# A change to a kernel

A Trainium2 kernel in raw Bass. Each change is traced through the code before it is run; then its result is given, and at the end why.

## The inputs

From the reference program:

~~~python
kernel_name = 'mk_cond_resid_d1_seqx_r4_12d635'
_drawn_inputs = setup_inputs
def setup_inputs(seed: int=0):
    np.random.seed(seed)
    _w = jnp.asarray
    def _rec_inputs():
        import jax
        import jax.numpy as jnp
        _rk = jax.random.key(seed)
        x = -7.109e-05 + 0.9999 * jax.random.normal(jax.random.fold_in(_rk, 1), (32, 64, 1024), jnp.float32)
        _lenS = 64 - jax.random.randint(jax.random.fold_in(_rk, 7), (32,), 0, max(1, 64 // 4) + 1, jnp.int32)
        _lenS2 = 64 - jax.random.randint(jax.random.fold_in(_rk, 8), (32,), 0, max(1, 64 // 4) + 1, jnp.int32)
        condB_scale = 0.000342416 + 0.0128191 * jax.random.normal(jax.random.fold_in(_rk, 11), (32,), jnp.float32)
        itok_Bx4096x4096_0_255 = jax.random.randint(jax.random.fold_in(_rk, 12), (32, 1024, 1024), 0, 64, jnp.int32)
        condB_wscale = jax.random.uniform(jax.random.fold_in(_rk, 13), (32,), jnp.float32, 0.0, 0.00091742)
        itok_Bx4096_0_255 = jax.random.randint(jax.random.fold_in(_rk, 15), (32, 1024), 0, 64, jnp.int32)
        condB_bscale = jax.random.uniform(jax.random.fold_in(_rk, 16), (32,), jnp.float32, 0.0, 0.000800939)
        return (x, condB_scale, itok_Bx4096x4096_0_255, condB_wscale, itok_Bx4096_0_255, condB_bscale, _lenS)
    x, condB_scale, itok_Bx4096x4096_0_255, condB_wscale, itok_Bx4096_0_255, condB_bscale, _lenS = _rec_inputs()
    def _L0_cond_setup():
        import jax, jax.numpy as jnp
        import numpy as np
        key = jax.random.key(seed)
        ks = jax.random.split(key, 10)
        N, OUT, IN = (8, 1024, 1024)
        B, S = (8, 512)
        return {'x': jax.random.normal(ks[0], (B, S, IN), dtype=jnp.float32), 'weight': jax.random.normal(ks[1], (OUT, IN), dtype=jnp.float32) * 0.02, 'bias': jax.random.normal(ks[2], (OUT,), dtype=jnp.float32) * 0.02, 'scale': jax.random.normal(ks[3], (N,), dtype=jnp.float32) * 0.01, 'wq': jax.random.randint(ks[4], (N, OUT, IN), 0, 64, dtype=jnp.int32), 'wscale': jax.random.uniform(ks[5], (N,), dtype=jnp.float32) * 0.001, 'wzp': jax.random.randint(ks[6], (N,), 0, 64, dtype=jnp.int32), 'bq': jax.random.randint(ks[7], (N, OUT), 0, 64, dtype=jnp.int32), 'bscale': jax.random.uniform(ks[8], (N,), dtype=jnp.float32) * 0.001, 'bzp': jax.random.randint(ks[9], (N,), 0, 64, dtype=jnp.int32)}
    _L0_cond_all = _L0_cond_setup()
    _L0_cond_in = {k: v for k, v in _L0_cond_all.items() if k in ('weight', 'bias')}
    del _L0_cond_all
    return {'x': x, 'condB_scale': condB_scale, 'itok_Bx4096x4096_0_255': itok_Bx4096x4096_0_255, 'condB_wscale': condB_wscale, 'itok_Bx4096_0_255': itok_Bx4096_0_255, 'condB_bscale': condB_bscale, '_lenS': _lenS, 'L0_cond_weight': _L0_cond_in['weight'], 'L0_cond_bias': _L0_cond_in['bias']}
def setup_inputs(seed=0):
    import zlib
    import numpy as np
    out = dict(_drawn_inputs(seed))
    spreads = {}
    factors = {'condB_scale': 38.424,
     'condB_wscale': 200.0,
     'condB_bscale': 200.0,
     'L0_cond_weight': 200.0,
     'L0_cond_bias': 200.0}
    for name, (base, spread) in spreads.items():
        noise = np.random.default_rng([zlib.crc32(name.encode()), seed]).standard_normal(out[name].shape)
        drawn = base * np.exp(spread * noise) if base else spread * noise
        out[name] = jnp.asarray(drawn.astype(out[name].dtype))
    for name, factor in factors.items():
        out[name] = (out[name] * factor).astype(out[name].dtype)
    return out
~~~

## The kernel

This version passes the check below.

~~~python
from contextlib import ExitStack
import concourse.bass as bass
from concourse import mybir
ALU = mybir.AluOpType
ACT = mybir.ActivationFunctionType
AX = mybir.AxisListType
F32 = mybir.dt.float32
I32 = mybir.dt.int32
P = 128
H = P // 2
F = 4
G = P // F
BANK = 512
RING = 5
X_TILE = 4
def cond_linear_residual(nc: bass.Bass, x, scale, wq, wscale, bq, bscale, zp, weight, bias, out):
    N, OUT, IN = wq.shape
    TOK = x.shape[0] * x.shape[1]
    KT = IN // P
    TT = TOK // P
    QT = BANK // P
    Q = TT // QT
    NB = OUT // P
    SLOT = 2 * IN
    NF = N // F
    UNITS = OUT // H
    PAIRS = Q // 2
    assert Q == 4 and N % F == 0 and TT % X_TILE == 0 and NF > RING and H == 2 * G
    x_rows = x.rearrange("b s k -> (b s) k").rearrange("(p t) k -> p t k", t=TT)
    out_rows = out.rearrange("b s o -> (b s) o").rearrange("(p t) o -> p t o", t=TT)
    ctx = ExitStack()
    with ctx:
        def sb(name, shape, dt=F32):
            return ctx.enter_context(nc.sbuf_tensor(name, shape, dt))
        def sem(name):
            return ctx.enter_context(nc.semaphore(name))
        ring = sb("ring", [P, RING, SLOT], I32)
        xT = sb("xT", [P, KT, TOK])
        W = sb("W", [P, 2, SLOT])
        stage = sb("stage", [P, SLOT])
        folded = sb("folded", [P, BANK])
        WT = sb("WT", [P, 2, KT, H])
        yT = sb("yT", [P, 2, BANK])
        y = sb("y", [P, TT, OUT])
        ident = sb("ident", [P, P])
        pick = sb("pick", [P, F, G])
        fold = sb("fold", [P, G])
        group = sb("group", [P, F])
        scale_all = sb("scale_all", [P, N])
        wscale_all = sb("wscale_all", [P, N])
        zp_all = sb("zp_all", [P, N], I32)
        coef = sb("coef", [P, N])
        coef_f = sb("coef_f", [P, NF])
        zp_terms = sb("zp_terms", [P, N])
        zp_sum = sb("zp_sum", [P, 1])
        bscale_col = sb("bscale_col", [N, 1])
        zp_col = sb("zp_col", [N, 1], I32)
        zp_colf = sb("zp_colf", [N, 1])
        b_coef = sb("b_coef", [N + 1, 1])
        b_col = sb("b_col", [P, UNITS])
        acc = ctx.enter_context(nc.psum_tensor("acc", [P, Q, BANK], F32))
        turn = ctx.enter_context(nc.psum_tensor("turn", [P, 4, BANK], F32))
        tile_loaded = [sem(f"tile_loaded{s}") for s in range(RING)]
        x_loaded = [sem(f"x_loaded{i}") for i in range(TT // X_TILE)]
        stage_loaded = sem("stage_loaded")
        coefs_loaded = sem("coefs_loaded")
        bias_loaded = sem("bias_loaded")
        stage_zeroed = sem("stage_zeroed")
        zeroed = sem("zeroed")
        picked = sem("picked")
        ident_ready = sem("ident_ready")
        resid_added = sem("resid_added")
        setup = sem("setup")
        coef_ready = sem("coef_ready")
        b_rows_ready = sem("b_rows_ready")
        b_done = sem("b_done")
        b_taken = sem("b_taken")
        x_turned = sem("x_turned")
        xT_ready = sem("xT_ready")
        summed = sem("summed")
        w_added = sem("w_added")
        w_folded = sem("w_folded")
        w_turned = sem("w_turned")
        half_folded = sem("half_folded")
        half_ready = sem("half_ready")
        WT_ready = sem("WT_ready")
        bank_done = sem("bank_done")
        yT_ready = sem("yT_ready")
        y_turned = sem("y_turned")
        banks_free = sem("banks_free")
        stored = sem("stored")
        block = ctx.enter_context(nc.Block())
        b_rows = W[0:N + 1, 1, 0:OUT]
        bq_rows = W[0:N, 1, OUT:2 * OUT].bitcast(I32)
        def x_turn(t):
            return turn[:, t % 2 * 2:t % 2 * 2 + 2, :].rearrange("p s f -> p (s f)")
        def y_bank(u, b):
            return y[:, 2 * b * QT:2 * (b + 1) * QT, u * H:(u + 1) * H].rearrange("p (h t) o -> p t h o", h=2)
        def bank(u, b):
            return u % 2 * PAIRS + b
        def as_bank(u, b):
            return acc[:, bank(u, b), :].rearrange("p (t h o) -> p t h o", h=2, o=H)
        def last_bank(q):
            return (bank(UNITS - 1, 0) + q) % Q
        def last_turned(q):
            return acc[:, last_bank(q), 0:BANK // 2].rearrange("p (t h o) -> p t h o", h=2, o=H)
        def last_y(q):
            return y[:, q * QT:(q + 1) * QT, OUT - H:OUT].rearrange("p (h t) o -> p t h o", h=2)
        def last_added(s):
            return turn[:, (UNITS - 1 + s) % 2, 0:BANK // 2]
        def last_folded(s):
            return folded[:, s * BANK // 2:(s + 1) * BANK // 2]
        def last_w_turned(s):
            return turn[:, 2 + (UNITS - 1 + s) % 2, 0:BANK // 2].rearrange("k (j r c) -> k j r c", r=2, c=G)
        def last_WT(s):
            return WT[:, (UNITS - 1) % 2, s * KT // 2:(s + 1) * KT // 2, :].rearrange("k j (c r) -> k j r c", r=2)
        def paired_rows(rows):
            return rows.rearrange("(c r) k -> c (r k)", r=2)
        @block.sync
        def _(sp):
            for i in range(TT // X_TILE):
                sp.dma_start(y[:, i * X_TILE:(i + 1) * X_TILE, :], x_rows[:, i * X_TILE:(i + 1) * X_TILE, :]
                             ).then_inc(x_loaded[i], 16)
            for t in range(UNITS * NF):
                u, i = t // NF, t % NF
                if t >= RING:
                    sp.wait_ge(summed, t - RING + 1)
                sp.dma_start(ring[:, t % RING, :],
                             wq[i:N:NF, u * H:(u + 1) * H, :].rearrange("a (c r) k -> c a (r k)", r=2)
                             ).then_inc(tile_loaded[t % RING], 16)
                if i == RING and u + 1 < UNITS:
                    sp.wait_ge(summed, u * NF + 1)
                    sp.dma_start(stage[0:P:F, :], paired_rows(weight[(u + 1) * H:(u + 2) * H, :])
                                 ).then_inc(stage_loaded, 16)
            sp.wait_ge(banks_free, (UNITS - 2) * PAIRS)
            sp.dma_start(out_rows[:, :, 0:(NB - 1) * P], y[:, :, 0:(NB - 1) * P]).then_inc(stored, 16)
            for q in range(Q):
                sp.wait_ge(banks_free, (UNITS - 1) * PAIRS + q + 1)
                sp.dma_start(out_rows[:, q * QT:(q + 1) * QT, (NB - 1) * P:],
                             y[:, q * QT:(q + 1) * QT, (NB - 1) * P:]).then_inc(stored, 16)
            sp.wait_ge(stored, 16 * (1 + Q))
        @block.gpsimd
        def _(pool):
            nc.gpsimd.memset(stage[:, :], 0.0).then_inc(stage_zeroed, 1)
            nc.gpsimd.memset(ident[:, :], 0.0).then_inc(zeroed, 1)
            nc.gpsimd.memset(pick[:, :, :], 0.0).then_inc(zeroed, 1)
            pool.wait_ge(zeroed, 2)
            nc.gpsimd.affine_select(out=ident[:, :], in_=ident[:, :], compare_op=ALU.not_equal, fill=1.0,
                                    base=0, pattern=[[-1, P]], channel_multiplier=1).then_inc(ident_ready, 1)
            for a in range(F):
                nc.gpsimd.affine_select(out=pick[:, a, :], in_=pick[:, a, :], compare_op=ALU.not_equal, fill=1.0,
                                        base=-a, pattern=[[-F, G]], channel_multiplier=1).then_inc(picked, 1)
            pool.wait_ge(picked, F)
            for u in range(UNITS):
                pool.wait_ge(stage_loaded, 16 * (u + 1))
                for r in range(2):
                    at = r * IN + u * H + r
                    diag = stage[:, at:at + H - 1:2]
                    nc.gpsimd.tensor_tensor(diag, diag, pick[:, 0, :], ALU.add).then_inc(resid_added, 1)
        @block.vector
        def _(dve):
            dve.wait_ge(picked, F)
            nc.vector.reduce_sum(fold[:, :], pick[:, :, :].rearrange("p a c -> p c a"), axis=AX.X).then_inc(setup, 1)
            nc.vector.reduce_sum(group[:, :], pick[:, :, :], axis=AX.X).then_inc(setup, 1)
            dve.wait_ge(coefs_loaded, 3 * 16)
            nc.vector.tensor_tensor(coef[:, :], scale_all[:, :], wscale_all[:, :], ALU.mult).then_inc(setup, 1)
            nc.vector.tensor_tensor(zp_terms[:, :], scale_all[:, :], zp_all[:, :], ALU.mult).then_inc(setup, 1)
            dve.wait_ge(setup, 4)
            nc.vector.tensor_scalar(coef_f[:, :], coef[:, 0:NF], group[:, 0:1], None, ALU.mult).then_inc(coef_ready, 1)
            nc.vector.reduce_sum(zp_sum[:, :], zp_terms[:, :], axis=AX.X).then_inc(setup, 1)
            for a in range(1, F):
                dve.wait_ge(coef_ready, a)
                nc.vector.scalar_tensor_tensor(
                    out=coef_f[:, :], in0=coef[:, a * NF:(a + 1) * NF], scalar=group[:, a:a + 1], in1=coef_f[:, :],
                    op0=ALU.mult, op1=ALU.add).then_inc(coef_ready, 1)
            dve.wait_ge(coef_ready, F)
            def bias_rows():
                dve.wait_ge(bias_loaded, 5 * 16)
                nc.vector.memset(b_coef[N:N + 1, :], 1.0).then_inc(b_rows_ready, 1)
                nc.vector.tensor_copy(zp_colf[:, :], zp_col[:, :]).then_inc(setup, 1)
                dve.wait_ge(setup, 6)
                nc.vector.tensor_scalar(b_rows[0:N, :], bq_rows[:, :], bscale_col[:, 0:1], zp_colf[:, 0:1],
                                        ALU.mult, ALU.add).then_inc(b_rows_ready, 1)
            for t in range(UNITS * NF):
                u, i = t // NF, t % NF
                part = W[:, u % 2, :]
                if i == 0:
                    dve.wait_ge(resid_added, 2 * (u + 1))
                    if u == 1:
                        dve.wait_ge(b_done, 1)
                    if u >= 2:
                        dve.wait_ge(w_added, u - 1)
                if t == RING - 1:
                    bias_rows()
                dve.wait_ge(tile_loaded[t % RING], 16 * (t // RING + 1))
                if i:
                    dve.wait_ge(summed, t)
                nc.vector.scalar_tensor_tensor(
                    out=part, in0=ring[:, t % RING, :], scalar=coef_f[:, i:i + 1],
                    in1=part if i else stage[:, :], op0=ALU.mult, op1=ALU.add).then_inc(summed, 1)
            dve.wait_ge(w_added, UNITS + 1)
            dve.wait_ge(setup, 6)
            nc.vector.tensor_scalar(last_folded(1), last_added(1), zp_sum[:, 0:1], None, ALU.add).then_inc(half_folded, 1)
            dve.wait_ge(w_turned, UNITS + 1)
            nc.vector.tensor_copy(last_WT(1), last_w_turned(1)).then_inc(half_ready, 1)
            for q in range(Q):
                dve.wait_ge(y_turned, (UNITS - 1) * PAIRS + q + 1)
                nc.vector.tensor_copy(last_y(q), last_turned(q)).then_inc(banks_free, 1)
        @block.tensor
        def _(pe):
            pe.wait_ge(ident_ready, 1)
            for t in range(TT):
                if t % X_TILE == 0:
                    pe.wait_ge(x_loaded[t // X_TILE], 16)
                if t >= 2:
                    pe.wait_ge(xT_ready, t - 1)
                for k in range(KT):
                    mm = nc.tensor.transpose(x_turn(t)[:, k * P:(k + 1) * P],
                                             y[:, t, k * P:(k + 1) * P], ident[:, :])
                mm.then_inc(x_turned, 1)
            pe.wait_ge(b_rows_ready, 2)
            for u in range(UNITS):
                for p0 in range(0, P, H):
                    mm = nc.tensor.matmul(acc[p0:p0 + H, 0, u:u + 1], b_rows[:, u * H:(u + 1) * H], b_coef[:, :],
                                          start=True, stop=True)
            mm.then_inc(b_done, 1)
            pe.wait_ge(xT_ready, TT)
            pe.wait_ge(setup, 1)
            def add_w(u):
                pe.wait_ge(summed, (u + 1) * NF)
                if u >= 2:
                    pe.wait_ge(w_folded, u - 1)
                for j in range(4):
                    rows = W[:, u % 2, j % 2 * IN:(j % 2 + 1) * IN].rearrange("p (m h k) -> p h m k", h=2, k=P)
                    mm = nc.tensor.matmul(turn[j * G:(j + 1) * G, u % 2, :], fold[:, :], rows[:, j // 2, :, :],
                                          start=True, stop=True)
                mm.then_inc(w_added, 1)
            def turn_w(u):
                pe.wait_ge(w_folded, u + 1)
                if u >= 2:
                    pe.wait_ge(WT_ready, u - 1)
                for m in range(KT // 2):
                    mm = nc.tensor.transpose(turn[:, 2 + u % 2, m * P:(m + 1) * P], folded[:, m * P:(m + 1) * P],
                                             ident[:, :])
                mm.then_inc(w_turned, 1)
            def turn_back(u, b):
                pe.wait_ge(yT_ready, u * PAIRS + b + 1)
                for t in range(QT):
                    mm = nc.tensor.transpose(acc[:, bank(u, b), t * P:(t + 1) * P], yT[:, b, t * P:(t + 1) * P],
                                             ident[:, :])
                mm.then_inc(y_turned, 1)
            def add_last():
                u = UNITS - 1
                pe.wait_ge(summed, UNITS * NF)
                for s in range(2):
                    pe.wait_ge(w_folded, u - s)
                    for j in range(4):
                        rows = W[:, u % 2, j % 2 * IN:(j % 2 + 1) * IN].rearrange("p (m h k) -> p h m k", h=2, k=P)
                        mm = nc.tensor.matmul(last_added(s)[j * G:(j + 1) * G, :], fold[:, :],
                                              rows[:, j // 2, 2 * s:2 * s + 2, :], start=True, stop=True)
                    mm.then_inc(w_added, 1)
            def turn_last():
                for s in range(2):
                    if s == 0:
                        pe.wait_ge(w_folded, UNITS)
                    else:
                        pe.wait_ge(half_folded, 1)
                    for m in range(2):
                        mm = nc.tensor.transpose(turn[:, 2 + (UNITS - 1 + s) % 2, m * P:(m + 1) * P],
                                                 last_folded(s)[:, m * P:(m + 1) * P], ident[:, :])
                    mm.then_inc(w_turned, 1)
            add_w(0)
            turn_w(0)
            pe.wait_ge(b_taken, 1)
            for u in range(UNITS - 1):
                pe.wait_ge(WT_ready, u + 1)
                for b in range(PAIRS):
                    if u >= 2:
                        pe.wait_ge(banks_free, (u - 2) * PAIRS + b + 1)
                    for k in range(KT):
                        for h in range(2):
                            at = (2 * b + h) * BANK
                            mm = nc.tensor.matmul(acc[h * H:(h + 1) * H, bank(u, b), :], WT[:, u % 2, k, :],
                                                  xT[:, k, at:at + BANK], start=(k == 0), stop=(k == KT - 1))
                    mm.then_inc(bank_done, 1)
                if u + 2 < UNITS:
                    add_w(u + 1)
                    turn_back(u, 0)
                    turn_w(u + 1)
                else:
                    add_last()
                    turn_back(u, 0)
                    turn_last()
                turn_back(u, 1)
            def back(q):
                pe.wait_ge(yT_ready, (UNITS - 1) * PAIRS + q + 1)
                for t in range(QT // 2):
                    mm = nc.tensor.transpose(acc[:, last_bank(q), t * P:(t + 1) * P],
                                             yT[:, q % 2, t * P:(t + 1) * P], ident[:, :])
                mm.then_inc(y_turned, 1)
            pe.wait_ge(WT_ready, UNITS)
            for q in range(Q):
                pe.wait_ge(banks_free, (UNITS - 3 if q < PAIRS else UNITS - 2) * PAIRS + q % PAIRS + 1)
                for k in range(KT):
                    if q == 0 and k == KT // 2:
                        pe.wait_ge(half_ready, 1)
                    for h in range(2):
                        at = q * BANK + h * (BANK // 2)
                        mm = nc.tensor.matmul(acc[h * H:(h + 1) * H, last_bank(q), 0:BANK // 2],
                                              WT[:, (UNITS - 1) % 2, k, :], xT[:, k, at:at + BANK // 2],
                                              start=(k == 0), stop=(k == KT - 1))
                mm.then_inc(bank_done, 1)
                if q:
                    back(q - 1)
            back(Q - 1)
        @block.scalar
        def _(act):
            def everywhere(v):
                return v.rearrange("(a n) -> a n", a=1).to_broadcast([P, N])
            def column(v):
                return v.rearrange("(n a) -> n a", a=1)
            act.dma_start(scale_all[:, :], everywhere(scale)).then_inc(coefs_loaded, 16)
            act.dma_start(wscale_all[:, :], everywhere(wscale)).then_inc(coefs_loaded, 16)
            act.dma_start(zp_all[:, :], everywhere(zp)).then_inc(coefs_loaded, 16)
            act.wait_ge(stage_zeroed, 1)
            act.dma_start(stage[0:P:F, :], paired_rows(weight[0:H, :])).then_inc(stage_loaded, 16)
            act.dma_start(b_coef[0:N, :], column(scale)).then_inc(bias_loaded, 16)
            act.dma_start(bscale_col[:, :], column(bscale)).then_inc(bias_loaded, 16)
            act.dma_start(zp_col[:, :], column(zp)).then_inc(bias_loaded, 16)
            act.dma_start(bq_rows[:, :], bq).then_inc(bias_loaded, 16)
            act.dma_start(b_rows[N:N + 1, :], bias.rearrange("(a n) -> a n", a=1)).then_inc(bias_loaded, 16)
            for t in range(TT):
                act.wait_ge(x_turned, t + 1)
                nc.scalar.copy(xT[:, :, t * P:(t + 1) * P],
                               x_turn(t).rearrange("k (j p) -> k j p", p=P)).then_inc(xT_ready, 1)
            act.wait_ge(b_done, 1)
            nc.scalar.copy(b_col[:, :], acc[:, 0, 0:UNITS]).then_inc(b_taken, 1)
            act.wait_ge(b_taken, 1)
            act.wait_ge(setup, 5)
            def take_folded(u):
                act.wait_ge(w_added, u + 1)
                if u:
                    act.wait_ge(w_turned, u)
                nc.scalar.activation(folded[:, :], turn[:, u % 2, :], ACT.Identity,
                                     bias=zp_sum[:, 0:1]).then_inc(w_folded, 1)
            def take_w(u):
                act.wait_ge(w_turned, u + 1)
                nc.scalar.copy(WT[:, u % 2, :, :].rearrange("k j (c r) -> k j r c", r=2),
                               turn[:, 2 + u % 2, :].rearrange("k (j r c) -> k j r c", r=2, c=G)).then_inc(WT_ready, 1)
            def take_product(u, b):
                act.wait_ge(bank_done, u * PAIRS + b + 1)
                nc.scalar.activation(yT[:, b, :], acc[:, bank(u, b), :], ACT.Identity,
                                     bias=b_col[:, u:u + 1]).then_inc(yT_ready, 1)
            def take_result(u, b):
                act.wait_ge(y_turned, u * PAIRS + b + 1)
                nc.scalar.copy(y_bank(u, b), as_bank(u, b)).then_inc(banks_free, 1)
            take_folded(0)
            take_w(0)
            for u in range(UNITS - 1):
                take_product(u, 0)
                take_product(u, 1)
                if u + 2 < UNITS:
                    take_folded(u + 1)
                    take_w(u + 1)
                else:
                    act.wait_ge(w_added, UNITS)
                    act.wait_ge(w_turned, UNITS - 1)
                    nc.scalar.activation(last_folded(0), last_added(0), ACT.Identity,
                                         bias=zp_sum[:, 0:1]).then_inc(w_folded, 1)
                    act.wait_ge(w_turned, UNITS)
                    nc.scalar.copy(last_WT(0), last_w_turned(0)).then_inc(WT_ready, 1)
                take_result(u, 0)
                take_result(u, 1)
            for q in range(Q):
                if q >= 2:
                    act.wait_ge(y_turned, (UNITS - 1) * PAIRS + q - 1)
                act.wait_ge(bank_done, (UNITS - 1) * PAIRS + q + 1)
                nc.scalar.activation(yT[:, q % 2, 0:BANK // 2], acc[:, last_bank(q), 0:BANK // 2], ACT.Identity,
                                     bias=b_col[:, UNITS - 1:UNITS]).then_inc(yT_ready, 1)
_INS = ['x', 'condB_scale', 'itok_Bx4096x4096_0_255', 'condB_wscale', 'itok_Bx4096_0_255', 'condB_bscale',
        '_lenS', 'L0_cond_weight', 'L0_cond_bias']
_OUTS = [((32, 64, 1024), 'float32')]
def kernel(**inputs):
    import numpy as _np
    import concourse.bacc as _bacc
    from concourse import mybir as _mybir
    from concourse.bass_utils import run_bass_kernel_spmd as _run
    nc = _bacc.Bacc("TRN2", target_bir_lowering=False, num_devices=1)
    arrays, args = {}, []
    for name in _INS:
        a = _np.ascontiguousarray(inputs[name])
        arrays[f"in_{name}_dram"] = a
        args.append(nc.dram_tensor(f"in_{name}_dram", a.shape, _mybir.dt.from_np(a.dtype), kind="ExternalInput").ap())
    for i, (shape, dtype) in enumerate(_OUTS):
        dt = _mybir.dt.from_np(_np.dtype(dtype))
        args.append(nc.dram_tensor(f"out_{i}_dram", shape, dt, kind="ExternalOutput").ap())
    cond_linear_residual(nc, *args)
    r = _run(nc, [arrays], core_ids=[0])
    got = tuple(r.results[0][f"out_{i}_dram"] for i in range(len(_OUTS)))
    return got[0]
~~~

## The check

Each version is built for the chip and then run in the instruction-level simulator with its race detector on. The run must end, and the outputs must be finite and agree with the reference within bounds. A version can fail by a data race, a semaphore race, a deadlock, NaN or inf, wrong values, a read of memory that it has not written, or a refusal by the build. The simulator fills memory that was never written with NaN and refuses most reads of bytes that still belong to an earlier tile.

## Change 1, to the kernel above

~~~diff
--- before.py
+++ after.py
@@ -8,10 +8,13 @@
 I32 = mybir.dt.int32
 P = 128
 H = P // 2
-F = 4
+R = 4
+F = P * R // H
 G = P // F
+C = 32
+S = C // G
 BANK = 512
-RING = 5
+RING = 3
 X_TILE = 4
 def cond_linear_residual(nc: bass.Bass, x, scale, wq, wscale, bq, bscale, zp, weight, bias, out):
     N, OUT, IN = wq.shape
@@ -21,11 +24,13 @@
     QT = BANK // P
     Q = TT // QT
     NB = OUT // P
-    SLOT = 2 * IN
+    SLOT = R * IN
+    W_PLACES = 1
+    LAST_STEPS = R // 2
     NF = N // F
     UNITS = OUT // H
     PAIRS = Q // 2
-    assert Q == 4 and N % F == 0 and TT % X_TILE == 0 and NF > RING and H == 2 * G
+    assert Q == 4 and N % F == 0 and TT % X_TILE == 0 and H == R * G and R % 2 == 0
     x_rows = x.rearrange("b s k -> (b s) k").rearrange("(p t) k -> p t k", t=TT)
     out_rows = out.rearrange("b s o -> (b s) o").rearrange("(p t) o -> p t o", t=TT)
     ctx = ExitStack()
@@ -36,15 +41,15 @@
             return ctx.enter_context(nc.semaphore(name))
         ring = sb("ring", [P, RING, SLOT], I32)
         xT = sb("xT", [P, KT, TOK])
-        W = sb("W", [P, 2, SLOT])
-        stage = sb("stage", [P, SLOT])
+        W = sb("W", [P, W_PLACES, SLOT])
+        wgt = sb("wgt", [H, IN])
         folded = sb("folded", [P, BANK])
-        WT = sb("WT", [P, 2, KT, H])
+        WT = sb("WT", [P, KT, H])
         yT = sb("yT", [P, 2, BANK])
         y = sb("y", [P, TT, OUT])
         ident = sb("ident", [P, P])
         pick = sb("pick", [P, F, G])
-        fold = sb("fold", [P, G])
+        fold = sb("fold", [P, S, C])
         group = sb("group", [P, F])
         scale_all = sb("scale_all", [P, N])
         wscale_all = sb("wscale_all", [P, N])
@@ -62,10 +67,9 @@
         turn = ctx.enter_context(nc.psum_tensor("turn", [P, 4, BANK], F32))
         tile_loaded = [sem(f"tile_loaded{s}") for s in range(RING)]
         x_loaded = [sem(f"x_loaded{i}") for i in range(TT // X_TILE)]
-        stage_loaded = sem("stage_loaded")
+        wgt_loaded = sem("wgt_loaded")
         coefs_loaded = sem("coefs_loaded")
         bias_loaded = sem("bias_loaded")
-        stage_zeroed = sem("stage_zeroed")
         zeroed = sem("zeroed")
         picked = sem("picked")
         ident_ready = sem("ident_ready")
@@ -90,8 +94,8 @@
         banks_free = sem("banks_free")
         stored = sem("stored")
         block = ctx.enter_context(nc.Block())
-        b_rows = W[0:N + 1, 1, 0:OUT]
-        bq_rows = W[0:N, 1, OUT:2 * OUT].bitcast(I32)
+        b_rows = yT[0:N + 1, :, :].rearrange("p s f -> p (s f)")
+        bq_rows = b_rows[0:N, :].bitcast(I32)
         def x_turn(t):
             return turn[:, t % 2 * 2:t % 2 * 2 + 2, :].rearrange("p s f -> p (s f)")
         def y_bank(u, b):
@@ -111,11 +115,15 @@
         def last_folded(s):
             return folded[:, s * BANK // 2:(s + 1) * BANK // 2]
         def last_w_turned(s):
-            return turn[:, 2 + (UNITS - 1 + s) % 2, 0:BANK // 2].rearrange("k (j r c) -> k j r c", r=2, c=G)
+            return turn[:, 2 + (UNITS - 1 + s) % 2, 0:BANK // 2].rearrange("k (j r c) -> k j r c", r=R, c=G)
         def last_WT(s):
-            return WT[:, (UNITS - 1) % 2, s * KT // 2:(s + 1) * KT // 2, :].rearrange("k j (c r) -> k j r c", r=2)
-        def paired_rows(rows):
-            return rows.rearrange("(c r) k -> c (r k)", r=2)
+            return WT[:, s * KT // 2:(s + 1) * KT // 2, :].rearrange("k j (c r) -> k j r c", r=R)
+        def unit_rows(u):
+            return weight[u * H:(u + 1) * H, :]
+        def every_other(rows, h):
+            return rows.rearrange("p (m h k) -> p h m k", h=2, k=P)[:, h, :, :]
+        def sums_of(u, r):
+            return W[:, u % W_PLACES, r * IN:(r + 1) * IN]
         @block.sync
         def _(sp):
             for i in range(TT // X_TILE):
@@ -125,13 +133,15 @@
                 u, i = t // NF, t % NF
                 if t >= RING:
                     sp.wait_ge(summed, t - RING + 1)
-                sp.dma_start(ring[:, t % RING, :],
-                             wq[i:N:NF, u * H:(u + 1) * H, :].rearrange("a (c r) k -> c a (r k)", r=2)
-                             ).then_inc(tile_loaded[t % RING], 16)
-                if i == RING and u + 1 < UNITS:
-                    sp.wait_ge(summed, u * NF + 1)
-                    sp.dma_start(stage[0:P:F, :], paired_rows(weight[(u + 1) * H:(u + 2) * H, :])
-                                 ).then_inc(stage_loaded, 16)
+                src = wq[i:N:NF, u * H:(u + 1) * H, :]
+                if t + 1 < UNITS * NF:
+                    sp.dma_start(ring[:, t % RING, :], src.rearrange("a (c r) k -> c a (r k)", r=R)
+                                 ).then_inc(tile_loaded[t % RING], 16)
+                else:
+                    for r in range(0, R, 2):
+                        sp.dma_start(ring[:, t % RING, r * IN:(r + 2) * IN],
+                                     src.rearrange("a (c h r) k -> h c a (r k)", h=R // 2, r=2)[r // 2, :, :, :]
+                                     ).then_inc(tile_loaded[t % RING], 16)
             sp.wait_ge(banks_free, (UNITS - 2) * PAIRS)
             sp.dma_start(out_rows[:, :, 0:(NB - 1) * P], y[:, :, 0:(NB - 1) * P]).then_inc(stored, 16)
             for q in range(Q):
@@ -141,31 +151,31 @@
             sp.wait_ge(stored, 16 * (1 + Q))
         @block.gpsimd
         def _(pool):
-            nc.gpsimd.memset(stage[:, :], 0.0).then_inc(stage_zeroed, 1)
             nc.gpsimd.memset(ident[:, :], 0.0).then_inc(zeroed, 1)
             nc.gpsimd.memset(pick[:, :, :], 0.0).then_inc(zeroed, 1)
-            pool.wait_ge(zeroed, 2)
+            nc.gpsimd.memset(fold[:, :, :], 0.0).then_inc(zeroed, 1)
+            pool.wait_ge(zeroed, 3)
             nc.gpsimd.affine_select(out=ident[:, :], in_=ident[:, :], compare_op=ALU.not_equal, fill=1.0,
                                     base=0, pattern=[[-1, P]], channel_multiplier=1).then_inc(ident_ready, 1)
             for a in range(F):
                 nc.gpsimd.affine_select(out=pick[:, a, :], in_=pick[:, a, :], compare_op=ALU.not_equal, fill=1.0,
                                         base=-a, pattern=[[-F, G]], channel_multiplier=1).then_inc(picked, 1)
-            pool.wait_ge(picked, F)
             for u in range(UNITS):
-                pool.wait_ge(stage_loaded, 16 * (u + 1))
-                for r in range(2):
-                    at = r * IN + u * H + r
-                    diag = stage[:, at:at + H - 1:2]
-                    nc.gpsimd.tensor_tensor(diag, diag, pick[:, 0, :], ALU.add).then_inc(resid_added, 1)
+                pool.wait_ge(wgt_loaded, 16 * (u + 1))
+                diag = wgt[:, u * H:(u + 1) * H]
+                nc.gpsimd.tensor_tensor(diag, diag, ident[0:H, 0:H], ALU.add).then_inc(resid_added, 1)
         @block.vector
         def _(dve):
             dve.wait_ge(picked, F)
-            nc.vector.reduce_sum(fold[:, :], pick[:, :, :].rearrange("p a c -> p c a"), axis=AX.X).then_inc(setup, 1)
+            dve.wait_ge(zeroed, 3)
+            for s in range(S):
+                nc.vector.reduce_sum(fold[:, s, s * G:(s + 1) * G], pick[:, :, :].rearrange("p a c -> p c a"),
+                                     axis=AX.X).then_inc(setup, 1)
             nc.vector.reduce_sum(group[:, :], pick[:, :, :], axis=AX.X).then_inc(setup, 1)
             dve.wait_ge(coefs_loaded, 3 * 16)
             nc.vector.tensor_tensor(coef[:, :], scale_all[:, :], wscale_all[:, :], ALU.mult).then_inc(setup, 1)
             nc.vector.tensor_tensor(zp_terms[:, :], scale_all[:, :], zp_all[:, :], ALU.mult).then_inc(setup, 1)
-            dve.wait_ge(setup, 4)
+            dve.wait_ge(setup, S + 3)
             nc.vector.tensor_scalar(coef_f[:, :], coef[:, 0:NF], group[:, 0:1], None, ALU.mult).then_inc(coef_ready, 1)
             nc.vector.reduce_sum(zp_sum[:, :], zp_terms[:, :], axis=AX.X).then_inc(setup, 1)
             for a in range(1, F):
@@ -178,28 +188,28 @@
                 dve.wait_ge(bias_loaded, 5 * 16)
                 nc.vector.memset(b_coef[N:N + 1, :], 1.0).then_inc(b_rows_ready, 1)
                 nc.vector.tensor_copy(zp_colf[:, :], zp_col[:, :]).then_inc(setup, 1)
-                dve.wait_ge(setup, 6)
+                dve.wait_ge(setup, S + 5)
                 nc.vector.tensor_scalar(b_rows[0:N, :], bq_rows[:, :], bscale_col[:, 0:1], zp_colf[:, 0:1],
                                         ALU.mult, ALU.add).then_inc(b_rows_ready, 1)
             for t in range(UNITS * NF):
                 u, i = t // NF, t % NF
-                part = W[:, u % 2, :]
-                if i == 0:
-                    dve.wait_ge(resid_added, 2 * (u + 1))
-                    if u == 1:
-                        dve.wait_ge(b_done, 1)
-                    if u >= 2:
-                        dve.wait_ge(w_added, u - 1)
+                if i == 0 and u >= W_PLACES:
+                    dve.wait_ge(w_added, u - W_PLACES + 1)
                 if t == RING - 1:
                     bias_rows()
-                dve.wait_ge(tile_loaded[t % RING], 16 * (t // RING + 1))
-                if i:
-                    dve.wait_ge(summed, t)
-                nc.vector.scalar_tensor_tensor(
-                    out=part, in0=ring[:, t % RING, :], scalar=coef_f[:, i:i + 1],
-                    in1=part if i else stage[:, :], op0=ALU.mult, op1=ALU.add).then_inc(summed, 1)
+                last = t + 1 == UNITS * NF
+                for r in range(0, R, 2) if last else [0]:
+                    cols = slice(r * IN, (r + 2) * IN) if last else slice(0, SLOT)
+                    part, ints = W[:, u % W_PLACES, cols], ring[:, t % RING, cols]
+                    dve.wait_ge(tile_loaded[t % RING], 16 * (t // RING + 1 + r // 2))
+                    if i == 0:
+                        nc.vector.tensor_scalar(part, ints, coef_f[:, i:i + 1], None, ALU.mult).then_inc(summed, 1)
+                    else:
+                        dve.wait_ge(summed, t)
+                        nc.vector.scalar_tensor_tensor(out=part, in0=ints, scalar=coef_f[:, i:i + 1], in1=part,
+                                                       op0=ALU.mult, op1=ALU.add).then_inc(summed, 1)
             dve.wait_ge(w_added, UNITS + 1)
-            dve.wait_ge(setup, 6)
+            dve.wait_ge(setup, S + 4)
             nc.vector.tensor_scalar(last_folded(1), last_added(1), zp_sum[:, 0:1], None, ALU.add).then_inc(half_folded, 1)
             dve.wait_ge(w_turned, UNITS + 1)
             nc.vector.tensor_copy(last_WT(1), last_w_turned(1)).then_inc(half_ready, 1)
@@ -225,16 +235,26 @@
                                           start=True, stop=True)
             mm.then_inc(b_done, 1)
             pe.wait_ge(xT_ready, TT)
-            pe.wait_ge(setup, 1)
+            pe.wait_ge(setup, S)
+            selected = [ident[0:H, 0:H].rearrange("p (c r) -> p r c", r=R)[:, e * S:(e + 1) * S, :] for e in range(2)]
+            def begin_add(u, to, m0, m1):
+                for j in range(4):
+                    nc.tensor.matmul(to[j * C:(j + 1) * C, :], selected[j % 2],
+                                     every_other(wgt[:, :], j // 2)[:, m0:m1, :], start=True, stop=False)
+            def add_groups(u, to, m0, m1):
+                for s in range(S):
+                    for j in range(4):
+                        mm = nc.tensor.matmul(to[j * C:(j + 1) * C, :], fold[:, s, :],
+                                              every_other(sums_of(u, j % 2 * S + s), j // 2)[:, m0:m1, :],
+                                              start=False, stop=(s == S - 1))
+                mm.then_inc(w_added, 1)
             def add_w(u):
-                pe.wait_ge(summed, (u + 1) * NF)
+                pe.wait_ge(resid_added, u + 1)
                 if u >= 2:
                     pe.wait_ge(w_folded, u - 1)
-                for j in range(4):
-                    rows = W[:, u % 2, j % 2 * IN:(j % 2 + 1) * IN].rearrange("p (m h k) -> p h m k", h=2, k=P)
-                    mm = nc.tensor.matmul(turn[j * G:(j + 1) * G, u % 2, :], fold[:, :], rows[:, j // 2, :, :],
-                                          start=True, stop=True)
-                mm.then_inc(w_added, 1)
+                begin_add(u, turn[:, u % 2, :], 0, KT // 2)
+                pe.wait_ge(summed, (u + 1) * NF)
+                add_groups(u, turn[:, u % 2, :], 0, KT // 2)
             def turn_w(u):
                 pe.wait_ge(w_folded, u + 1)
                 if u >= 2:
@@ -251,14 +271,17 @@
                 mm.then_inc(y_turned, 1)
             def add_last():
                 u = UNITS - 1
-                pe.wait_ge(summed, UNITS * NF)
-                for s in range(2):
-                    pe.wait_ge(w_folded, u - s)
-                    for j in range(4):
-                        rows = W[:, u % 2, j % 2 * IN:(j % 2 + 1) * IN].rearrange("p (m h k) -> p h m k", h=2, k=P)
-                        mm = nc.tensor.matmul(last_added(s)[j * G:(j + 1) * G, :], fold[:, :],
-                                              rows[:, j // 2, 2 * s:2 * s + 2, :], start=True, stop=True)
-                    mm.then_inc(w_added, 1)
+                pe.wait_ge(resid_added, UNITS)
+                pe.wait_ge(w_folded, u)
+                for h in range(2):
+                    begin_add(u, last_added(h), 2 * h, 2 * h + 2)
+                pe.wait_ge(summed, UNITS * NF + LAST_STEPS - 2)
+                pe.wait_ge(banks_free, (UNITS - 3) * PAIRS + 1)
+                for k in range(2):
+                    nc.tensor.matmul(acc[:, last_bank(0), :], xT[:, k, 0:P], xT[:, k, 0:BANK], start=True, stop=True)
+                pe.wait_ge(summed, UNITS * NF + LAST_STEPS - 1)
+                for h in range(2):
+                    add_groups(u, last_added(h), 2 * h, 2 * h + 2)
             def turn_last():
                 for s in range(2):
                     if s == 0:
@@ -280,7 +303,7 @@
                     for k in range(KT):
                         for h in range(2):
                             at = (2 * b + h) * BANK
-                            mm = nc.tensor.matmul(acc[h * H:(h + 1) * H, bank(u, b), :], WT[:, u % 2, k, :],
+                            mm = nc.tensor.matmul(acc[h * H:(h + 1) * H, bank(u, b), :], WT[:, k, :],
                                                   xT[:, k, at:at + BANK], start=(k == 0), stop=(k == KT - 1))
                     mm.then_inc(bank_done, 1)
                 if u + 2 < UNITS:
@@ -307,7 +330,7 @@
                     for h in range(2):
                         at = q * BANK + h * (BANK // 2)
                         mm = nc.tensor.matmul(acc[h * H:(h + 1) * H, last_bank(q), 0:BANK // 2],
-                                              WT[:, (UNITS - 1) % 2, k, :], xT[:, k, at:at + BANK // 2],
+                                              WT[:, k, :], xT[:, k, at:at + BANK // 2],
                                               start=(k == 0), stop=(k == KT - 1))
                 mm.then_inc(bank_done, 1)
                 if q:
@@ -322,8 +345,7 @@
             act.dma_start(scale_all[:, :], everywhere(scale)).then_inc(coefs_loaded, 16)
             act.dma_start(wscale_all[:, :], everywhere(wscale)).then_inc(coefs_loaded, 16)
             act.dma_start(zp_all[:, :], everywhere(zp)).then_inc(coefs_loaded, 16)
-            act.wait_ge(stage_zeroed, 1)
-            act.dma_start(stage[0:P:F, :], paired_rows(weight[0:H, :])).then_inc(stage_loaded, 16)
+            act.dma_start(wgt[:, :], unit_rows(0)).then_inc(wgt_loaded, 16)
             act.dma_start(b_coef[0:N, :], column(scale)).then_inc(bias_loaded, 16)
             act.dma_start(bscale_col[:, :], column(bscale)).then_inc(bias_loaded, 16)
             act.dma_start(zp_col[:, :], column(zp)).then_inc(bias_loaded, 16)
@@ -336,17 +358,18 @@
             act.wait_ge(b_done, 1)
             nc.scalar.copy(b_col[:, :], acc[:, 0, 0:UNITS]).then_inc(b_taken, 1)
             act.wait_ge(b_taken, 1)
-            act.wait_ge(setup, 5)
+            act.wait_ge(setup, S + 4)
             def take_folded(u):
                 act.wait_ge(w_added, u + 1)
                 if u:
                     act.wait_ge(w_turned, u)
                 nc.scalar.activation(folded[:, :], turn[:, u % 2, :], ACT.Identity,
                                      bias=zp_sum[:, 0:1]).then_inc(w_folded, 1)
+                act.dma_start(wgt[:, :], unit_rows(u + 1)).then_inc(wgt_loaded, 16)
             def take_w(u):
                 act.wait_ge(w_turned, u + 1)
-                nc.scalar.copy(WT[:, u % 2, :, :].rearrange("k j (c r) -> k j r c", r=2),
-                               turn[:, 2 + u % 2, :].rearrange("k (j r c) -> k j r c", r=2, c=G)).then_inc(WT_ready, 1)
+                nc.scalar.copy(WT[:, :, :].rearrange("k j (c r) -> k j r c", r=R),
+                               turn[:, 2 + u % 2, :].rearrange("k (j r c) -> k j r c", r=R, c=G)).then_inc(WT_ready, 1)
             def take_product(u, b):
                 act.wait_ge(bank_done, u * PAIRS + b + 1)
                 nc.scalar.activation(yT[:, b, :], acc[:, bank(u, b), :], ACT.Identity,
~~~

### Trace

1. The diff, in order.
   - Constants: R=4, F=8, G=16, C=32, S=2, RING=3. From these, SLOT=4096, NF=4, UNITS=16, PAIRS=2, W_PLACES=1 and LAST_STEPS=2.
   - Buffers: `W` has one place, `wgt` [64,1024] replaces `stage`, `WT` loses its second place, and `fold` becomes [128,2,32].
   - Semaphores: `wgt_loaded` replaces `stage_loaded`, and `stage_zeroed` goes.
   - `b_rows` and `bq_rows` move from `W` to `yT`.
   - SP: ring loads take four rows per partition. The last tile is split into two DMAs on one semaphore.
   - Pool: `fold` is zeroed, `pool.wait_ge(picked, F)` goes, and `ident` is added to `wgt`.
   - DVE: `setup` counts change, unit starts use `tensor_scalar`, and the last tile takes two steps.
   - PE: `begin_add`/`add_groups` accumulate in PSUM. `add_last` gains two filler matmuls.
   - ACT: it reloads `wgt` after each fold and writes the single `WT`.

2. Space, in bytes per partition. ring 49152, xT 65536, W 16384, wgt 4096, folded 2048, WT 2048, yT 4096 and y 65536 make 208896. The small tensors are ident 512, pick 512, fold 256, group 32, five [P,N] tensors 640, coef_f 16, five one-column tensors 20 and b_col 64, together 2052. The total is 210948. The Trainium skill gives about 208 KiB usable, so about 1,900 bytes remain. Rounding the few tiny tensors to 32 bytes adds under 200. It fits.

3. Do the rows and sums keep their meaning? Partition c*8+a of the ring holds rows c*4+r of batch i+4a. `pick` is 1 at p=8c+a, and `coef[:, a*NF:(a+1)*NF]` matches the batch. For block j, `fold[:, s, :]` puts row r=(j%2)*2+s at partition 32j+16s+c, and `selected[j%2]` orders the weight rows the same way. After the transpose the columns are (m, h, r, c), which is what `"k (j r c)"` with r=4, c=16 reads. The values are consistent.

4. Do the accumulation groups clear each other? Block j writes partitions 32j to 32j+31, exactly one quadrant, with `start=True` once. The Trainium skill (PSUM) says `first_mm` clears the bank over the quadrants written, so four blocks in one bank are independent. Both s passes then add. The last unit's halves use banks 1 and 0 of `turn`. Closed.

5. `yT` as bias scratch: DMAs write partitions 0..31 and 32, and DVE converts after `bias_loaded` 80. PE reads after `b_rows_ready` 2, and ACT writes `yT` only after `b_done`. Every byte is written before its read. The in-place conversion has equal element widths and identical addresses. Closed.

6. `setup`: fold gives 2, group 3, coef 4, zp_terms 5, zp_sum 6, zp_colf 7. The waits S=2, S+3=5, S+4=6 and S+5=7 each name the needed value. The `fold` memset is covered by `dve.wait_ge(zeroed, 3)`.

7. `wgt` reuse: ACT reloads unit u+1 after `w_added` u+1, whose increment sits on the last matmul of add u, and the PE completes in order. Pool waits for 16(u+1), and PE begins on `resid_added` u+1. The last reload is for unit 15. For `W`, unit 1 waits `w_added` 1 and unit 15 waits 15. For `WT`, `take_w(u+1)` waits for a transpose issued after the products of unit u. The last halves wait `w_turned` 16 and 17. No cycle appears: ACT reloads before the PE needs the next weights.

8. Pool reads `ident[0:H, 0:H]` after `affine_select` wrote it, and the removed wait left nothing on `ident_ready`. Does anything order them? `wgt_loaded` comes from an ACT DMA with no tie to Pool. Eight other selects stand between, and both accesses use the same partitions, hence the same Q7 cores. The Trainium skill (GPSIMD) describes stale bytes when a different core wrote the partitions, and each core finishes its share of one instruction before starting the next. That favours this read on the chip. A detector that asks for a semaphore on same-engine reads could still object, so a data race stays possible here.

9. `add_last`: `summed` reaches 63 after t=62, then 64 and 65 from the two last steps. PE waits 64, then 65. The filler writes `acc` bank `last_bank(0)`=2 after `banks_free` 27, which is `take_result(13, 0)` of the same bank. The later product restarts with `start=True`. Waiting `w_folded` 15 frees both `turn` banks. Harmless.

10. Ring semaphores: first trips t=0,1,2 fill slots 0,1,2. t=3 waits `summed` 1 and reuses slot 0, and DVE waits 32. A middle trip, t=30, waits `summed` 28, and DVE waits 16*11=176. Each slot has one DMA in flight up to t=62, because the previous contents were consumed after their own full count.

11. Last trip, t=63, slot 0. Earlier loads t=0,3,...,60 number 21, so `tile_loaded[0]` is 336. After `sp.wait_ge(summed, t - RING + 1)`, that is 61, SP issues two DMAs back to back. Both carry `.then_inc(tile_loaded[t % RING], 16)`, with no wait between them. DVE waits `16 * (t // RING + 1 + r // 2)`: 352 for the first half, 368 for the second. Can 352 be met before the first half has landed? Its 16 increments come separately from up to 16 engines, and so do the second DMA's. Eight from each also make 352. The Trainium skill (DMA) says exactly this: with two DMAs in flight on one semaphore, a wait for the first multiple of 16 can pass early, and completion is not FIFO per issuing engine. The first `scalar_tensor_tensor` reads columns 0:2048, bytes of the first DMA, on the strength of that wait. Nothing else covers it. Only 368 is unambiguous.

12. Weighing: layout, space, accumulation, buffer reuse and progress all close. The wait for 352 is one that increments of two different DMAs can meet, whatever the schedule before it. The `ident` read in step 8 comes earlier but is only a possible objection, since in-order work of the same cores backs it. The forecast is a semaphore race on `tile_loaded[0]`, with a data race second.

Verdict before the run: it fails with a semaphore race (chance of passing: 17 in 100).

### Result

The version was refused by the build.

~~~text
AssertionError: matmul: the stationary operand (lhsT) lowers to [[128, 64], [1, 2], [4, 16]], which must be a [K, M] pattern with exactly one free dimension (got 3 dims including the partition dim); slice or rearrange lhsT so its free dims merge (the compiler back end: "RHS AP can only have one free dimension")
  line 219, in cond_linear_residual: @block.tensor
  line 295, in _: add_w(0)
  line 255, in add_w: begin_add(u, turn[:, u % 2, :], 0, KT // 2)
  line 242, in begin_add: nc.tensor.matmul(to[j * C:(j + 1) * C, :], selected[j % 2],
~~~

## Trying a fix

The build refuses the first `begin_add` matmul. `selected` views `ident[0:H, 0:H]` as `"p (c r) -> p r c"` and takes two of the four values of r. In the message, [128, 64] is the partition dimension, [1, 2] the two r and [4, 16] the sixteen c. After the last c the next r starts at offset 1, not 64, so the two free dimensions cannot merge, and `lhsT` allows one. The change's line `selected = ...` set it off. A repair needs 32 evenly spaced columns per block; single-r matmuls would start outputs at partition 16. Loading row `c*4+r` of `wgt` into partition `r*16+c` makes each selection a plain slice of `ident`, without a new buffer. The residual's columns must then be viewed in the same order.

~~~diff
--- before.py
+++ after.py
@@ -120,5 +120,5 @@
             return WT[:, s * KT // 2:(s + 1) * KT // 2, :].rearrange("k j (c r) -> k j r c", r=R)
         def unit_rows(u):
-            return weight[u * H:(u + 1) * H, :]
+            return weight[u * H:(u + 1) * H, :].rearrange("(c r) k -> r c k", r=R)
         def every_other(rows, h):
             return rows.rearrange("p (m h k) -> p h m k", h=2, k=P)[:, h, :, :]
@@ -163,6 +163,7 @@
             for u in range(UNITS):
                 pool.wait_ge(wgt_loaded, 16 * (u + 1))
-                diag = wgt[:, u * H:(u + 1) * H]
-                nc.gpsimd.tensor_tensor(diag, diag, ident[0:H, 0:H], ALU.add).then_inc(resid_added, 1)
+                diag = wgt[:, u * H:(u + 1) * H].rearrange("p (c r) -> p r c", r=R)
+                nc.gpsimd.tensor_tensor(diag, diag, ident[0:H, 0:H].rearrange("p (r c) -> p r c", r=R),
+                                        ALU.add).then_inc(resid_added, 1)
         @block.vector
         def _(dve):
@@ -237,5 +238,5 @@
             pe.wait_ge(xT_ready, TT)
             pe.wait_ge(setup, S)
-            selected = [ident[0:H, 0:H].rearrange("p (c r) -> p r c", r=R)[:, e * S:(e + 1) * S, :] for e in range(2)]
+            selected = [ident[0:H, e * C:(e + 1) * C] for e in range(2)]
             def begin_add(u, to, m0, m1):
                 for j in range(4):
~~~

Each stationary operand is now 64 partitions by 32 adjacent columns, so the refusal should go. Partition 32e+16s+c holds row 4c+2e+s, the row `fold` places there, and the identity meets that row's own column. No bytes or counts change. The run is now exposed to what the refusal hid: the wait for 352 in step 11, which two DMAs in flight can fill, and the unguarded `ident` read in step 8. A race from one of them is the likelier outcome. Chance of passing: 15 in 100.

The patched version failed with a data race.

~~~text
RaceCondition: Single-core race (core 0)
READ(ident) without proper synchronization with prior op WRITE(ident) which is Pool instruction #9, but this READ is only synchronized with Pool instructions through #7.
Prior Instruction I-199 :  PL TensorScalarAffineSelect out=[dt.float32@ident_set:[[128, 128], [1, 128]]] in=[R[Pool_val_1065353216_200], dt.float32@ident_set:[[128, 128], [1, 128]]] base=0 pattern=[[-1, 128]] channel_multiplier=1 compare_op=AluOpType.not_equal fill_value=nan  update:S[ident_ready]++1
Current Instruction I-227 :  PL TensorTensor wait:S[wgt_loaded]>=16 out=[dt.float32@wgt_set:[[1024, 64], [1, 4], [4, 16]]] in=[dt.float32@wgt_set:[[1024, 64], [1, 4], [4, 16]], dt.float32@ident_set:[[128, 64], [1, 64]]] op=AluOpType.add  update:S[resid_added]++1
~~~

### A second try, on top of the first

The first try's cause and patch held: the build accepts the matmul, and a fault it hid now shows. I-199, Pool's `affine_select`, writes `ident` and raises `ident_ready`. I-227, the unit's `tensor_tensor`, reads it after waiting only for `wgt_loaded`, raised by an ACT DMA untied to Pool's work. The last Pool wait before that is `zeroed` 3, so the write, Pool #9, is unconfirmed, as step 8 suspected. The change set this off by adding `ident` in place of `pick` and dropping `pool.wait_ge(picked, F)` without a wait for its replacement. Pool must wait for `ident_ready` 1 before the unit loop. The same slip, a read without proof of its write, stands in step 11: two DMAs share `tile_loaded[0]`. A semaphore of its own for the second half keeps both halves in flight.

~~~diff
--- before.py
+++ after.py
@@ -69,4 +69,5 @@
         x_loaded = [sem(f"x_loaded{i}") for i in range(TT // X_TILE)]
         wgt_loaded = sem("wgt_loaded")
+        rest_loaded = sem("rest_loaded")
         coefs_loaded = sem("coefs_loaded")
         bias_loaded = sem("bias_loaded")
@@ -142,5 +143,5 @@
                         sp.dma_start(ring[:, t % RING, r * IN:(r + 2) * IN],
                                      src.rearrange("a (c h r) k -> h c a (r k)", h=R // 2, r=2)[r // 2, :, :, :]
-                                     ).then_inc(tile_loaded[t % RING], 16)
+                                     ).then_inc(rest_loaded if r else tile_loaded[t % RING], 16)
             sp.wait_ge(banks_free, (UNITS - 2) * PAIRS)
             sp.dma_start(out_rows[:, :, 0:(NB - 1) * P], y[:, :, 0:(NB - 1) * P]).then_inc(stored, 16)
@@ -161,4 +162,5 @@
                 nc.gpsimd.affine_select(out=pick[:, a, :], in_=pick[:, a, :], compare_op=ALU.not_equal, fill=1.0,
                                         base=-a, pattern=[[-F, G]], channel_multiplier=1).then_inc(picked, 1)
+            pool.wait_ge(ident_ready, 1)
             for u in range(UNITS):
                 pool.wait_ge(wgt_loaded, 16 * (u + 1))
@@ -203,5 +205,8 @@
                     cols = slice(r * IN, (r + 2) * IN) if last else slice(0, SLOT)
                     part, ints = W[:, u % W_PLACES, cols], ring[:, t % RING, cols]
-                    dve.wait_ge(tile_loaded[t % RING], 16 * (t // RING + 1 + r // 2))
+                    if r:
+                        dve.wait_ge(rest_loaded, 16)
+                    else:
+                        dve.wait_ge(tile_loaded[t % RING], 16 * (t // RING + 1))
                     if i == 0:
                         nc.vector.tensor_scalar(part, ints, coef_f[:, i:i + 1], None, ALU.mult).then_inc(summed, 1)
~~~

Pool reads `ident` only after its own `affine_select` has completed, and nothing that select needs depends on the loop, so no cycle arises. In the last tile, 352 on `tile_loaded[0]` now proves the first half and 16 on `rest_loaded` the second; with R=4 only r=0 and r=2 occur. One semaphore is added and no SBUF. The remaining risk is an ordering fault not yet reached, most likely around the single `WT` or `wgt`, whose waits appear complete. Chance of passing: 77 in 100.

The patched version passed the check.

The run confirms that the patched version passes the check; it was not run on a chip. The first patch cures the refusal and the second the reported race. By step 8's reasoning the same Q7 cores write and read these bytes of `ident`, so on a chip the added wait may have had no stale read to prevent. The `rest_loaded` hunks were not tested alone. The patched version keeps the change, but the source of each `wgt` load now has outermost size 4, so by the Trainium skill (DMA) at most four engines carry it. "Pool must wait for `ident_ready` 1 before the unit loop" is too narrow: a wait inside it, before the first read, would serve.

## Why change 1 failed

The deciding rule comes from the builder's message, which also quotes the compiler back end: a stationary operand has one free dimension. Before the change the add used only `fold[:, :]`, a whole packed tensor, as its stationary operand.

The second rule is the race detector's: a Pool read of bytes that an earlier Pool instruction wrote needs a wait or an explicit drain that covers that write, even on the same engine. Before the change the residual read `pick`, behind `pool.wait_ge(picked, F)`.

On a chip. The build refuses this version, so no program exists and nothing reaches a chip.

The trace in hindsight. Step 3 went wrong by omission. It closed `selected[j%2]` with "The values are consistent", having checked which weight rows the view picks but never whether its pattern is legal as lhsT. The other stationary operands, such as `fold[:, s, :]` and `WT[:, k, :]`, each have one free dimension.

Step 12 counted the layout as closed on the strength of that step and ranked a semaphore race first, though a build refusal precedes any run. It also put the `ident` read of step 8 second, as only a possible objection. Once the build accepted the kernel, that read was the fault the check reported. Program order on the same partitions did not satisfy the detector.

Step 11's arithmetic holds: 336 + 8 + 8 = 352, and the Trainium skill (DMA) warns of two DMAs in flight on one semaphore. No run reported this race: the first try's run stopped at the `ident` read, and the patched version gives the second half its own semaphore. Step 2's total of 210948 bytes also recomputes.

To carry over. When a change passes a rearranged and sliced view as a matmul's stationary operand, write out its [step, count] pairs and check that the free dimensions merge into one, separately from checking that it picks the right values.
